# A change to a kernel

A Trainium2 kernel in raw Bass. Each change is traced through the code before it is run; then its result is given, and at the end why.

## The inputs

From the reference program:

~~~python
kernel_name = 'mk_adj_ffn_d1_adj_r2_51ba83'
~~~

The reference program's inputs, by name, type and shape:

~~~text
x: float32 [10000, 128]
adj: float32 [10000, 10000]
L0_gnn_item_feat: float32 [10000, 128]
L0_gnn_W_item: float32 [128, 128]
L0_gnn_b_item: float32 [128]
L0_gnn_W_user: float32 [128, 128]
L0_gnn_b_user: float32 [128]
L0_ffn_gate_w: float32 [128, 8]
L0_ffn_gate_b: float32 [8]
L0_ffn_W1: float32 [8, 128, 256]
L0_ffn_b1: float32 [8, 256]
L0_ffn_W2: float32 [8, 256, 128]
L0_ffn_b2: float32 [8, 128]
~~~

## The kernel

This version passes the check below. Parts that the changes do not touch are left out, as marked.

~~~python
import concourse.bass as bass
from concourse import mybir
from contextlib import ExitStack
import numpy as np
P = 128
N = 10000
D = 128
E = 8
H = 256
HH = H // P
T = 500
NB = N // T
Q = 4
TQ = T // Q
KT = N // P
KREM = N - KT * P
CT = 2
NC = KT // CT
NPOS = NC + 1
RAW = 8
SPL = 4
GT = 3
GD = GT * D
NG = KT // GT
NPAIR = NG // 2
ISLOTS = 5
HBANKS = 4
# ... lines 28 to 33 stand in the diff
    return min(NG + 1, 2 * p // GT + HBANKS) if p >= 0 else 0
def groups_at(p):
    return range(groups_by(p - 1), groups_by(p))
# ... lines 37 to 54 stand in the diff
    ACT = mybir.ActivationFunctionType
    AX = mybir.AxisListType
    with ExitStack() as ctx:
        def sb(name, shape, dt=fp32):
            return ctx.enter_context(nc.sbuf_tensor(name, shape, dt))
        def bank(name):
            return ctx.enter_context(nc.psum_tensor(name, [P, 512], fp32))
# ... lines 62 to 73 stand in the diff
        gate_b_sb = sb("gate_b_sb", [P, Q * E])
# ... lines 75 to 93 stand in the diff
        xr_sb = sb("xr_sb", [P, Q * D])
        xt_sb = sb("xt_sb", [P, Q * D])
        stats_sb = [sb(f"stats_sb{n}", [TQ, Q * 6]) for n in range(2)]
# ... lines 97 to 103 left out
        sum_sb = sb("sum_sb", [TQ, Q])
        inv_sb = sb("inv_sb", [TQ, Q])
# ... lines 106 to 142 stand in the diff
        lo_ready = sem("lo_ready")
        adj_used = sem("adj_used")
# ... lines 145 to 152 left out
        u_kept = sem("u_kept")
        u_dense = sem("u_dense")
# ... lines 155 to 161 stand in the diff
        t_var = sem("t_var")
        t_rstd = sem("t_rstd")
        t_normed = sem("t_normed")
        t_back = sem("t_back")
        xn_hi_ready = sem("xn_hi_ready")
        xn_ready = sem("xn_ready")
        xn_lo_ready = sem("xn_lo_ready")
        logits_done = sem("logits_done")
        gate_step = sem("gate_step")
        shift_ready = sem("shift_ready")
        exp_ready = sem("exp_ready")
# ... lines 173 to 189 stand in the diff
            return ap.bitcast(fp32)
# ... lines 191 to 210 stand in the diff
                if c >= ISLOTS:
                    sp.wait_ge(h_product, 2 * (c - ISLOTS) + 2)
# ... lines 213 to 230 stand in the diff
                sp.dma_start(x_sb[:, :], xT[i]).then_inc(x_landed, 16)
            for p in range(NPOS):
# ... lines 233 to 235 left out
                    load_items(p // 3 + 2)
                load_step(0, p)
# ... lines 238 to 244 stand in the diff
                        sp.wait_ge(u_turned, i)
                        load_xr(i)
# ... lines 247 to 258 stand in the diff
            def user(i):
                pool.wait_ge(u_var, i + 1)
                nc.gpsimd.tensor_tensor(rstd_sb[0][:, :], var_sb[0][:, :], power_sb[:, :], ALU.pow).then_inc(u_rstd, 1)
            def tail(i):
                pool.wait_ge(t_var, i)
# ... lines 264 to 281 stand in the diff
            def h_hi_group(g):
                if g < NG:
# ... lines 284 to 296 stand in the diff
                n, odd = divmod(p - W_SPLIT, 2)
                if p >= W_SPLIT and odd == 0 and n < len(weight_parts):
                    hi, _, landed = weight_parts[n]
                    if n < len(w1_pieces):
                        act.wait_ge(const_landed, N_CONST)
                    else:
                        act.wait_ge(w2_landed[n - len(w1_pieces)], 16)
                    nc.scalar.activation(hi, landed, ACT.Copy).then_inc(w_hi_ready, 1)
            def user(i, p):
                if p == A_USER:
                    act.wait_ge(u_turned, i + 1)
                    nc.scalar.activation(xn_sb[:, :], ps_x[:, 0:T], ACT.Copy).then_inc(u_kept, 1)
            def tail(i, p):
# ... lines 310 to 359 stand in the diff
                    split_hi(i, p)
                    if not with_tail:
                        for g in groups_split_at(p):
                            h_hi_group(g)
                        weights(p)
                    if with_tail:
                        tail(i, p)
                    if with_finish:
                        experts(i - 1, p + NPOS)
                        if p == A_STORE:
                            finish(i)
                    if with_tail:
# ... lines 372 to 378 stand in the diff
            for p in range(NPOS):
                tail(NB, p)
# ... lines 381 to 386 left out
            finish(NB + 1)
            act.wait_ge(stored, 16 * NB)
# ... lines 389 to 407 stand in the diff
                                        ALU.subtract).then_inc(h_ready, 1)
            def h_lo_group(g):
# ... lines 410 to 434 stand in the diff
                last.then_inc(stats_done, 1)
                dve.wait_ge(stats_done, count)
                nc.vector.memset(var_sb[n][:, :], 0.0).then_inc(var_clear, 1)
                for q in range(Q):
                    last = nc.vector.bn_aggr(mv_sb[n][:, q * 2:(q + 1) * 2], stats_sb[n][:, q * 6:(q + 1) * 6])
                last.then_inc(moments_done, 1)
                dve.wait_ge(moments_done, count)
                nc.vector.tensor_scalar(var_sb[n][:, :], quarters(mv_sb[n][:, :], 2)[:, :, 1], EPS, None,
                                        ALU.add).then_inc(var_done, 1)
            def normalise(n, out, rows, done):
                for q in range(Q):
                    last = nc.vector.tensor_scalar(out[:, q * D:(q + 1) * D], rows[:, q * D:(q + 1) * D],
                                                   mv_sb[n][:, 2 * q:2 * q + 1], rstd_sb[n][:, q:q + 1],
                                                   ALU.subtract, ALU.mult)
                last.then_inc(done, 1)
            def user(i, p):
                if p == V_USTATS:
                    dve.wait_ge(xr_landed, i * 16 + 16)
                    moments(0, xr_sb[0:TQ, :], u_stats, u_moments, u_var, i + 1)
                if p == V_UNORM:
                    dve.wait_ge(u_rstd, i + 1)
                    normalise(0, xr_sb[0:TQ, :], xr_sb[0:TQ, :], u_normed)
            def tail(i, p):
# ... lines 458 to 475 stand in the diff
                prob = quarters(prob_sb[:, :], E)
                if p == V_LOGITS:
                    dve.wait_ge(logits_done, i)
                    nc.vector.tensor_tensor(logit_sb[:, :], ps_g[0:TQ, 0:Q * E], gate_b_sb[0:TQ, :], ALU.add).then_inc(gate_step, 1)
# ... lines 480 to 482 left out
                    nc.vector.tensor_tensor(quarters(shift_sb[:, :], E), by_e, top_sb[:, :].unsqueeze(2).to_broadcast([TQ, Q, E]),
                                            ALU.subtract).then_inc(shift_ready, 1)
# ... lines 485 to 501 left out
                if p == V_RANK:
                    dve.wait_ge(gate_step, step + 7)
                    nc.vector.tensor_tensor(quarters(eq_sb, E * E), quarters(eq_sb, E * E),
                                            before_sb[0:TQ, :].unsqueeze(1).to_broadcast([TQ, Q, E * E]),
                                            ALU.mult).then_inc(gate_step, 1)
                    dve.wait_ge(gate_step, step + 8)
                    nc.vector.tensor_tensor(gt_sb, gt_sb, eq_sb, ALU.add).then_inc(gate_step, 1)
                if p == V_WEIGHT:
                    dve.wait_ge(gate_step, step + 9)
                    nc.vector.tensor_reduce(rank_sb[:, :], gt_sb.rearrange("p (c f) -> p c f", f=E),
                                            AX.X, ALU.add).then_inc(rank_ready, 1)
# ... lines 513 to 545 stand in the diff
                    if not with_tail:
                        for g in groups_split_at(p):
                            h_lo_group(g)
                        weights(p)
                    if with_tail:
# ... lines 551 to 558 stand in the diff
            one_pass(0, False, False)
            one_pass(1, True, False)
            with dve.Fori(2, NB) as i:
                one_pass(i, True, True)
# ... lines 563 to 574 stand in the diff
            def h_group(g):
                b, c, half = g % HBANKS, g // 2, g % 2
                tiles = GT if g < NG else 1
                if half == 0:
                    pe.wait_ge(item_landed[c % ISLOTS], 16 * (c // ISLOTS + 1))
                if g >= HBANKS:
                    pe.wait_ge(h_ready, g - HBANKS + 1)
                for k in range(tiles):
                    at = half * GD + k * P
# ... lines 584 to 591 stand in the diff
                    h_group(g)
                pe.wait_ge(h_ready, min((CT * p + CT - 1) // GT, NG) + 1 if p < NC else NG + 1)
# ... lines 594 to 601 stand in the diff
                    m_hi = a_hi[q][:, c * T:(c + 1) * T]
# ... lines 603 to 609 stand in the diff
                    last = nc.tensor.transpose(ps_x[:, q * TQ:(q + 1) * TQ], rows[0:TQ, q * D:(q + 1) * D],
                                               ident_sb[0:TQ, 0:TQ])
                last.then_inc(done, 1)
# ... lines 613 to 635 stand in the diff
                    pe.wait_ge(x1_ready, i)
                    for q in range(Q):
                        last = nc.tensor.transpose(ps_v[0:TQ, q * D:(q + 1) * D], x1_sb[:, q * TQ:(q + 1) * TQ],
                                                   ident_sb[:, :])
                    last.then_inc(t_turned, 1)
                if p == T_BACK:
                    pe.wait_ge(t_normed, i)
# ... lines 643 to 649 left out
                if p == T_TRANS:
                    pe.wait_ge(cw_ready, i)
                    for q in range(Q):
                        last = nc.tensor.transpose(ps_g[0:E, q * TQ:(q + 1) * TQ], cw_sb[:, q * E:(q + 1) * E],
                                                   ident_sb[0:TQ, 0:TQ])
                    last.then_inc(cwT_done, 1)
            def experts(i, p):
                if p in STARTS:
                    e = STARTS.index(p)
# ... lines 659 to 687 stand in the diff
                        pe.wait_ge(relu_ready, i)
                    if not with_tail:
                        h_for(p)
                    if not with_tail and p == U_DENSE:
                        pe.wait_ge(const_landed, N_CONST)
                    adj_step(i, p)
                    if with_tail:
                        tail(i, p)
                    if with_finish:
                        experts(i - 1, p + NPOS)
                    if with_tail:
# ... lines 699 to 705 stand in the diff
            for p in range(NPOS):
                tail(NB, p)
# ... lines 708 to 711 left out
def kernel(x, adj, L0_gnn_item_feat, L0_gnn_W_item, L0_gnn_b_item, L0_gnn_W_user, L0_gnn_b_user, L0_ffn_gate_w,
# ... lines 713 to 717 left out
    x, adj, item, w_item, b_item, w_user, b_user, gate_w, gate_b, w1, b1, w2, b2 = (
        _np.asarray(a) for a in (x, adj, L0_gnn_item_feat, L0_gnn_W_item, L0_gnn_b_item, L0_gnn_W_user, L0_gnn_b_user,
# ... lines 720 to 739 stand in the diff
        "b_user": b_user.reshape(D, 1),
        "gate_w": gate_w,
        "gate_b_rows": _np.broadcast_to(_np.tile(gate_b, Q), (P, Q * E)),
# ... lines 743 to 752 stand in the diff
    args = [nc.dram_tensor(name, a.shape, _mybir.dt.from_np(a.dtype), kind="ExternalInput").ap()
            for name, a in arrays.items()]
# ... lines 755 to 758 left out
~~~

## The check

Each version is built for the chip and then run in the instruction-level simulator with its race detector on. The run must end, and the outputs must be finite and agree with the reference within bounds. A version can fail by a data race, a semaphore race, a deadlock, NaN or inf, wrong values, a read of memory that it has not written, or a refusal by the build. The simulator fills memory that was never written with NaN and refuses most reads of bytes that still belong to an earlier tile. The race detector takes semaphore waits and drains, with what follows from them, as order. Queue order serves between TensorE's matmuls and transposes, except in the row-tile case below; on another engine it does not order a compute instruction's write after an earlier compute instruction's read, whatever the distance. It also counts as data races, when nothing orders them, two engines on one PSUM bank and 32-partition quadrant, reads included; two matmuls from different row tiles of one tiling mode into one bank and quadrant; and two Pool instructions in which different Q7 cores both read or both write the same 16 partitions, the cores being counted from each operand's start partition. A wait on an engine's compute instruction covers its earlier compute instructions. Most reads of SBUF or PSUM bytes last written under another tensor's name are refused, padding included.

## Change 1, to the kernel above

~~~diff
--- before.py
+++ after.py
@@ -28,6 +28,8 @@
 EPS = 1e-5
 LO_ROW = 32
 GS = 9
+LO_REST = 2 * LO_ROW
+REST = LO_REST + KREM
 assert NC * CT == KT and NG * GT == KT and NPAIR * 2 == NG
 assert NPOS % RAW == 0 and NPOS % SPL == 0
 def groups_by(p):
@@ -37,18 +39,24 @@
 HLAG = 3
 def groups_split_at(p):
     return groups_at(0) if p == 0 else groups_at(p - HLAG) if p > HLAG else ()
-T_TURN, T_BACK, T_GATE, T_TRANS = 2, 10, 13, 23
+T_TURN, T_BACK, T_GATE, T_TRANS = 2, 9, 14, 23
 U_TURN, U_DENSE = 35, 38
-STARTS = (27, 31, 35, 39, 44, 49, 54, 59)
-NSPLIT = 6
-DOWN = [8 if e < NSPLIT else 6 for e in range(E)]
+STARTS = tuple(range(14, 14 + 5 * E, 5))
+DOWNS = tuple(p + 8 for p in STARTS)
+SCALES = (32, 34, 37, 40, 45, 50, 55, 60)
+ADDS = tuple(p + 1 for p in SCALES)
+SPREADS = 4
+S_SPREAD = (34, 34, 34, 35, 40, 45, 49, 54)
 W_SPLIT = 16
-AHEAD = 2
-A_RELU, A_TOKEN, A_NORM, A_EXP, A_SPLIT, A_SPREAD, A_STORE, A_KEEP, A_USER, A_FFN, A_SCALED = 2, 5, 12, 17, 25, 26, 31, 37, 38, 4, 6
-V_X1, V_STATS, V_NORM, V_LO, V_FINISH, V_USTATS, V_UNORM, V_FFN, V_SCALED = 2, 7, 9, 25, 29, 12, 34, 4, 7
-V_LOGITS, V_PROB, V_COMPARE, V_RANK, V_WEIGHT, V_SPREAD = 16, 18, 20, 21, 22, 26
+A_RELU, A_NORM, A_XN, A_EXP, A_SPREAD, A_SEND, A_STORE, A_USER, A_FFN, A_SCALED = 2, 11, 13, 17, 26, 27, 30, 38, 4, 6
+V_X1, V_STATS, V_NORM, V_LO, V_USTATS, V_UNORM, V_SCALED = 2, 5, 8, 12, 13, 34, 7
+V_LOGITS, V_PROB, V_COMPARE, V_RANK, V_WEIGHT = 16, 18, 20, 21, 22
+P_TAIL, P_USER = 6, 14
+def since(engine, semaphore, count):
+    if not isinstance(count, int) or count > 0:
+        engine.wait_ge(semaphore, count)
 def build(nc, adj_main, adj_rem, xT, xR, itemT, item_rem, w_itemT, b_item, w_userT, b_user, gate_w,
-          gate_b_rows, w1, b1, w2, b2, ident, before, pick, outT):
+          gate_b_rows, w1, b1, w2, b2, ident, before, outT):
     fp32 = mybir.dt.float32
     fp32r = mybir.dt.float32r
     ALU = mybir.AluOpType
@@ -62,12 +70,11 @@
         def sem(name):
             return ctx.enter_context(nc.semaphore(name))
         h_hi = sb("h_hi", [P, (KT + 1) * D], fp32r)
-        h_lo = sb("h_lo", [P, (KT + 1) * D], fp32r)
+        h_lo = sb("h_lo", [P, KT * D], fp32r)
         with ExitStack() as whole:
             raw = [whole.enter_context(nc.sbuf_tensor(f"raw{s}", [P, CT * T], fp32)) for s in range(RAW)]
         a_lo = [sb(f"a_lo{s}", [P, CT * T], fp32r) for s in range(RAW)]
         a_hi = [sb(f"a_hi{s}", [P, CT * T], fp32r) for s in range(SPL)]
-        w_item_sb = sb("w_item_sb", [P, D])
         w_user_sb = sb("w_user_sb", [P, D])
         b_user_sb = sb("b_user_sb", [P, 1])
         gate_w_sb = sb("gate_w_sb", [P, E])
@@ -75,19 +82,16 @@
         w1_hi = sb("w1_hi", [P, E * H], fp32r)
         w1_lo = sb("w1_lo", [P, E * H], fp32r)
         b1_sb = sb("b1_sb", [P, E * HH])
-        w2_hi = sb("w2_hi", [P, NSPLIT * HH * D], fp32r)
-        w2_lo = sb("w2_lo", [P, NSPLIT * HH * D], fp32r)
-        w2_sb = sb("w2_sb", [P, (E - NSPLIT) * HH * D])
-        b2_hi = sb("b2_hi", [P, D], fp32r)
-        b2_lo = sb("b2_lo", [P, D], fp32r)
+        w2_hi = sb("w2_hi", [P, E * HH * D], fp32r)
+        w2_lo = sb("w2_lo", [P, E * HH * D], fp32r)
+        b2_sb = sb("b2_sb", [P, E])
         ident_sb = sb("ident_sb", [P, P])
         before_sb = sb("before_sb", [P, E * E])
-        pick_sb = sb("pick_sb", [P, E * P], fp32r)
         power_sb = sb("power_sb", [TQ, Q])
         x_sb = sb("x_sb", [P, T])
         r_sb = sb("r_sb", [P, T])
         x1_sb = sb("x1_sb", [P, T])
-        x1_kept = sb("x1_kept", [P, T])
+        o_sb = sb("o_sb", [P, T])
         xn_sb = sb("xn_sb", [P, T])
         xn_hi = sb("xn_hi", [P, T], fp32r)
         xn_lo = sb("xn_lo", [P, T], fp32r)
@@ -106,37 +110,41 @@
         prob_sb = sb("prob_sb", [TQ, Q * E])
         rank_sb = sb("rank_sb", [TQ, Q * E])
         cw_sb = sb("cw_sb", [TQ, Q * E])
-        cw_parts = sb("cw_parts", [P, T], fp32r)
-        g_sb = [sb(f"g_sb{j}", [P, T]) for j in range(HH)]
+        cwT_sb = sb("cwT_sb", [E, T])
+        with ExitStack() as whole:
+            g_sb = [[whole.enter_context(nc.sbuf_tensor(f"g_sb{s}_{j}", [P, T], fp32)) for j in range(HH)] for s in range(2)]
+        g_lo = [[sb(f"g_lo{s}_{j}", [P, T], fp32r) for j in range(HH)] for s in range(2)]
         with ExitStack() as first_pass:
             items = [first_pass.enter_context(nc.sbuf_tensor(f"items{s}", [P, 2 * GD], fp32)) for s in range(ISLOTS)]
-        gs_hi = [[sb(f"gs_hi{s}_{j}", [P, T], fp32r) for j in range(HH)] for s in range(2)]
-        gs_sb = [sb(f"gs_sb{j}", [P, T]) for j in range(HH)]
-        gs_lo = [sb(f"gs_lo{j}", [P, T], fp32r) for j in range(HH)]
-        o_sb = r_sb
+            w_item_sb = first_pass.enter_context(nc.sbuf_tensor("w_item_sb", [P, D], fp32))
+            ones_sb = first_pass.enter_context(nc.sbuf_tensor("ones_sb", [P, P], fp32r))
+            bias_rows = first_pass.enter_context(nc.sbuf_tensor("bias_rows", [P, GD], fp32r))
+        g_hi = [[sb(f"g_hi{s}_{j}", [P, T], fp32r) for j in range(HH)] for s in range(2)]
+        spread_sb = [sb(f"spread_sb{s}", [P, T]) for s in range(SPREADS)]
+        t_sb = [sb(f"t_sb{s}", [P, T]) for s in range(2)]
+        scales = nc.dram_tensor("scales", (E, T), fp32).ap()
         gt_sb = xt_sb[0:TQ, 0:Q * E * E]
         eq_sb = xt_sb[0:TQ, Q * E * E:2 * Q * E * E]
         acc = bank("acc")
         ps_x = bank("ps_x")
         ps_v = bank("ps_v")
         ps_g = bank("ps_g")
-        ps_w = bank("ps_w")
         ps_z = [bank(f"ps_z{j}") for j in range(HH)]
-        ps_y = bank("ps_y")
-        ps_h = [ps_v, ps_g, ps_w, ps_z[0]]
+        ps_y = [bank(f"ps_y{s}") for s in range(2)]
+        ps_h = [ps_v, ps_g, ps_y[0], ps_z[0]]
         w_item_landed = sem("w_item_landed")
         b_item_landed = sem("b_item_landed")
-        pick_landed = [sem(f"pick_landed{n}") for n in range(2)]
         const_landed = sem("const_landed")
         item_landed = [sem(f"item_landed{s}") for s in range(ISLOTS)]
         bias_hi_ready = sem("bias_hi_ready")
+        rest_ready = sem("rest_ready")
         bias_ready = sem("bias_ready")
         h_product = sem("h_product")
         h_hi_ready = sem("h_hi_ready")
         h_ready = sem("h_ready")
         w_hi_ready = sem("w_hi_ready")
         w_ready = sem("w_ready")
-        w2_landed = [sem(f"w2_landed{n}") for n in range(-(-NSPLIT * HH * D // T))]
+        w2_landed = [sem(f"w2_landed{n}") for n in range(-(-E * HH * D // T))]
         power_ready = sem("power_ready")
         raw_landed = [sem(f"raw_landed{s}") for s in range(RAW)]
         hi_ready = sem("hi_ready")
@@ -155,7 +163,6 @@
         relu_ready = sem("relu_ready")
         x1_ready = sem("x1_ready")
         t_turned = sem("t_turned")
-        xt_ready = sem("xt_ready")
         t_stats = sem("t_stats")
         t_moments = sem("t_moments")
         var_clear = sem("var_clear")
@@ -173,17 +180,16 @@
         rank_ready = sem("rank_ready")
         cw_ready = sem("cw_ready")
         cwT_done = sem("cwT_done")
-        cw_hi_ready = sem("cw_hi_ready")
-        parts_ready = sem("parts_ready")
+        cwT_ready = sem("cwT_ready")
+        cw_stored = sem("cw_stored")
+        spread_landed = [sem(f"spread_landed{s}") for s in range(SPREADS)]
         z_done = sem("z_done")
-        spread_done = sem("spread_done")
         gelu_ready = sem("gelu_ready")
-        gs_ready = sem("gs_ready")
-        gs_hi_ready = sem("gs_hi_ready")
-        gs_lo_ready = sem("gs_lo_ready")
+        g_hi_ready = sem("g_hi_ready")
+        g_lo_ready = sem("g_lo_ready")
         down_done = sem("down_done")
-        kept_ready = sem("kept_ready")
-        out_ready = sem("out_ready")
+        scaled = sem("scaled")
+        added = sem("added")
         stored = sem("stored")
         block = ctx.enter_context(nc.Block())
         def val(ap):
@@ -191,20 +197,20 @@
         def quarters(ap, width):
             return ap.rearrange("p (q c) -> p q c", c=width)
         b_item_raw = xn_sb
-        b2_raw = xt_sb
-        landing = [g_sb[0], g_sb[1], r_sb, x1_sb, x1_kept]
+        landing = [g_sb[0][0], g_sb[0][1], r_sb, x1_sb, o_sb]
+        def expert(i, e):
+            return i * E + (e - E)
         def pieces(width):
             return [(landing[n], at, min(T, width - at)) for n, at in enumerate(range(0, width, T))]
         w1_pieces = pieces(E * H)
-        w2_pieces = pieces(NSPLIT * HH * D)
+        w2_pieces = pieces(E * HH * D)
         weight_parts = [(hi[:, at:at + width], lo[:, at:at + width], landed[:, 0:width])
                         for hi, lo, parts in ((w1_hi, w1_lo, w1_pieces), (w2_hi, w2_lo, w2_pieces))
                         for landed, at, width in parts]
-        pick_parts = [(slice(0, E * P // 2), raw[RAW - 1][:, 0:E * P // 2]), (slice(E * P // 2, E * P), xr_sb[:, 0:E * P // 2])]
         consts = [(ident_sb, ident), (w_user_sb, w_userT), (b_user_sb, b_user), (gate_w_sb, gate_w),
-                  (gate_b_sb, gate_b_rows), (b1_sb, b1), (w2_sb, w2[:, NSPLIT * HH * D:]),
+                  (gate_b_sb, gate_b_rows), (b1_sb, b1), (b2_sb, b2),
                   (before_sb, before)]
-        N_CONST = 16 * (len(consts) + 1 + len(w1_pieces))
+        N_CONST = 16 * (len(consts) + len(w1_pieces))
         @block.sync
         def _(sp):
             def load_items(c):
@@ -213,18 +219,14 @@
                 if c < NPAIR:
                     sp.dma_start(items[c % ISLOTS][:, :], itemT[c]).then_inc(item_landed[c % ISLOTS], 16)
                 else:
-                    sp.dma_start(items[c % ISLOTS][:, 0:KREM], item_rem).then_inc(item_landed[c % ISLOTS], 16)
+                    sp.dma_start(items[c % ISLOTS][:, 0:P], item_rem).then_inc(item_landed[c % ISLOTS], 16)
             def load_step(i, p):
                 s = p % RAW
-                if isinstance(i, int) and i == 0 and p < RAW:
-                    if s == RAW - 1:
-                        sp.wait_ge(bias_ready, 3)
-                else:
-                    sp.wait_ge(adj_used, i * NPOS + (p - RAW + 1))
+                since(sp, adj_used, i * NPOS + (p - RAW + 1))
                 if p < NC:
                     sp.dma_start(raw[s][:, :], adj_main[i, p]).then_inc(raw_landed[s], 16)
                 else:
-                    sp.dma_start(raw[s][0:KREM, 0:T], adj_rem[i]).then_inc(raw_landed[s], 16)
+                    sp.dma_start(raw[s][0:REST, 0:T], adj_rem[i]).then_inc(raw_landed[s], 16)
             def load_xr(i):
                 sp.dma_start(xr_sb[0:TQ, :], xR[i]).then_inc(xr_landed, 16)
             def load_x(i):
@@ -238,7 +240,16 @@
                 if p == RAW:
                     load_xr(0)
                     load_x(0)
-            with sp.Fori(1, NB) as i:
+            def spread(i, p):
+                for e in range(E):
+                    if p != S_SPREAD[e]:
+                        continue
+                    if e == 0:
+                        sp.wait_ge(cw_stored, i * 16)
+                    since(sp, scaled, expert(i, e) - (SPREADS - 1))
+                    sp.dma_start(spread_sb[e % SPREADS][:, :],
+                                 scales[e].partition_broadcast(P)).then_inc(spread_landed[e % SPREADS], 16)
+            def one_pass(i, with_finish):
                 for p in range(NPOS):
                     load_step(i, p)
                     if p == 2:
@@ -247,12 +258,22 @@
                     if p == RAW:
                         sp.wait_ge(x1_ready, i)
                         load_x(i)
+                    if with_finish:
+                        spread(i - 1, p + NPOS)
+                    spread(i, p)
+            one_pass(1, False)
+            with sp.Fori(2, NB) as i:
+                one_pass(i, True)
+            for p in range(NPOS):
+                spread(NB - 1, p + NPOS)
+                spread(NB, p)
+            for p in range(NPOS, 2 * NPOS):
+                spread(NB, p)
         @block.gpsimd
         def _(pool):
             nc.gpsimd.memset(power_sb[:, :], -0.5).then_inc(power_ready, 1)
             for dst, src in consts:
                 pool.dma_start(dst[:, :], src).then_inc(const_landed, 16)
-            pool.dma_start(b2_raw[:, 0:D], b2).then_inc(const_landed, 16)
             for landed, at, width in w1_pieces:
                 pool.dma_start(landed[:, 0:width], w1[:, at:at + width]).then_inc(const_landed, 16)
             pool.wait_ge(power_ready, 1)
@@ -264,18 +285,43 @@
                 nc.gpsimd.tensor_tensor(rstd_sb[1][:, :], var_sb[1][:, :], power_sb[:, :], ALU.pow).then_inc(t_rstd, 1)
             user(0)
             for n, (landed, at, width) in enumerate(w2_pieces):
-                pool.wait_ge(w_ready, 2 + n + 1)
+                pool.wait_ge(w_ready, n + 1)
                 pool.dma_start(landed[:, 0:width], w2[:, at:at + width]).then_inc(w2_landed[n], 16)
-            with pool.Fori(1, NB) as i:
-                tail(i)
-                user(i)
-            tail(NB)
+            def add(i, p):
+                for e in range(E):
+                    if p != ADDS[e]:
+                        continue
+                    pool.wait_ge(scaled, expert(i, e) + 1)
+                    if e == 0:
+                        since(pool, stored, i * 16 - 16)
+                        pool.wait_ge(x1_ready, i)
+                    else:
+                        pool.wait_ge(added, expert(i, e))
+                    nc.gpsimd.tensor_tensor(o_sb[:, :], x1_sb[:, :] if e == 0 else o_sb[:, :], t_sb[e % 2][:, :],
+                                            ALU.add).then_inc(added, 1)
+            def one_pass(i, with_finish):
+                for p in range(NPOS):
+                    if p == P_TAIL:
+                        tail(i)
+                    if p == P_USER:
+                        user(i)
+                    if with_finish:
+                        add(i - 1, p + NPOS)
+                    add(i, p)
+            one_pass(1, False)
+            with pool.Fori(2, NB) as i:
+                one_pass(i, True)
+            for p in range(NPOS):
+                if p == P_TAIL:
+                    tail(NB)
+                add(NB - 1, p + NPOS)
+                add(NB, p)
+            for p in range(NPOS, 2 * NPOS):
+                add(NB, p)
         @block.scalar
         def _(act):
             act.dma_start(b_item_raw[0:1, 0:D], b_item).then_inc(b_item_landed, 16)
             act.dma_start(w_item_sb[:, :], w_itemT).then_inc(w_item_landed, 16)
-            for n, (cols, landed) in enumerate(pick_parts):
-                act.dma_start(landed, pick[:, cols]).then_inc(pick_landed[n], 16)
             def h_hi_part(b, at, rows, cols, product):
                 act.wait_ge(h_product, product)
                 nc.scalar.activation(h_hi[0:rows, at], ps_h[b][0:rows, 0:cols], ACT.Copy).then_inc(h_hi_ready, 1)
@@ -284,13 +330,13 @@
                     h_hi_part(g % HBANKS, slice(g * GD, (g + 1) * GD), P, GD, g + 1)
                 else:
                     act.wait_ge(bias_hi_ready, 1)
-                    h_hi_part(g % HBANKS, slice(KT * D, (KT + 1) * D), KREM, D, g + 1)
+                    h_hi_part(g % HBANKS, slice(KT * D, (KT + 1) * D), REST, D, g + 1)
             def split_hi(i, p):
                 s, q = p % RAW, p % SPL
                 act.wait_ge(raw_landed[s], i * (16 * (NPOS // RAW)) + 16 * (p // RAW + 1))
                 if not (isinstance(i, int) and i == 0 and p < SPL):
                     act.wait_ge(adj_used, i * NPOS + (p - SPL + 1))
-                rows, cols = (P, CT * T) if p < NC else (KREM, T)
+                rows, cols = (P, CT * T) if p < NC else (REST, T)
                 nc.scalar.activation(a_hi[q][0:rows, 0:cols], raw[s][0:rows, 0:cols],
                                      ACT.Copy).then_inc(hi_ready, 1)
             def weights(p):
@@ -310,50 +356,39 @@
                 if p == A_RELU:
                     act.wait_ge(adj_used, i * NPOS)
                     nc.scalar.activation(r_sb[:, :], acc[:, 0:T], ACT.Relu, bias=b_user_sb[:, 0:1]).then_inc(relu_ready, 1)
-                if p == A_TOKEN:
-                    act.wait_ge(t_turned, i)
-                    nc.scalar.activation(xt_sb[0:TQ, :], ps_v[0:TQ, :], ACT.Copy).then_inc(xt_ready, 1)
                 if p == A_NORM:
                     act.wait_ge(t_back, i)
+                    since(act, z_done, (i - 1) * (E * HH))
+                    nc.scalar.activation(xn_hi[:, :], ps_x[:, 0:T], ACT.Copy).then_inc(xn_hi_ready, 1)
+                if p == A_XN:
+                    act.wait_ge(xn_lo_ready, i)
                     nc.scalar.activation(xn_sb[:, :], ps_x[:, 0:T], ACT.Copy).then_inc(xn_ready, 1)
-                if p == A_SPLIT:
-                    act.wait_ge(xn_ready, i)
-                    if not (isinstance(i, int) and i == 1):
-                        act.wait_ge(z_done, i * (E * HH) - E * HH)
-                    nc.scalar.activation(xn_hi[:, :], xn_sb[:, :], ACT.Copy).then_inc(xn_hi_ready, 1)
                 if p == A_EXP:
                     act.wait_ge(shift_ready, i)
                     nc.scalar.activation(exp_sb[:, :], shift_sb[:, :], ACT.Exp).then_inc(exp_ready, 1)
-                if p == A_KEEP:
-                    if not (isinstance(i, int) and i == 1):
-                        act.wait_ge(out_ready, i - 1)
-                        act.wait_ge(stored, i * 16 - 16)
-                    act.wait_ge(x1_ready, i)
-                    nc.scalar.activation(x1_kept[:, :], x1_sb[:, :], ACT.Copy).then_inc(kept_ready, 1)
                 if p == A_SPREAD:
                     act.wait_ge(cwT_done, i)
-                    nc.scalar.activation(cw_parts[0:E, :], ps_g[0:E, 0:T], ACT.Copy).then_inc(cw_hi_ready, 1)
+                    since(act, cw_stored, i * 16 - 16)
+                    nc.scalar.activation(cwT_sb[:, :], ps_g[0:E, 0:T], ACT.Copy).then_inc(cwT_ready, 1)
+                if p == A_SEND:
+                    act.wait_ge(cwT_ready, i)
+                    since(act, scaled, expert(i, 0))
+                    act.dma_start(scales, cwT_sb[:, :]).then_inc(cw_stored, 16)
             def experts(i, p):
                 if p - A_FFN in STARTS:
                     e = STARTS.index(p - A_FFN)
-                    if not (isinstance(i, int) and i == 1 and e == 0):
-                        if 0 < e <= NSPLIT:
-                            act.wait_ge(gs_lo_ready, i * (NSPLIT * HH) + HH * (e - NSPLIT))
-                        else:
-                            act.wait_ge(gs_ready, i * (E * HH) + HH * (e - E))
+                    since(act, down_done, expert(i, e) - 1)
                     for j in range(HH):
                         act.wait_ge(z_done, i * (E * HH) + (HH * (e - E) + j + 1))
-                        nc.scalar.activation(g_sb[j][:, :], ps_z[j][:, 0:T], ACT.Gelu,
+                        nc.scalar.activation(g_sb[e % 2][j][:, :], ps_z[j][:, 0:T], ACT.Gelu,
                                              bias=b1_sb[:, e * HH + j:e * HH + j + 1]).then_inc(gelu_ready, 1)
-                if p - A_SCALED in STARTS[:NSPLIT]:
+                if p - A_SCALED in STARTS:
                     e = STARTS.index(p - A_SCALED)
-                    if not (isinstance(i, int) and i == 1 and e < 2):
-                        act.wait_ge(down_done, i * E + (e - E - 1))
                     for j in range(HH):
-                        act.wait_ge(gs_ready, i * (E * HH) + (HH * (e - E) + j + 1))
-                        nc.scalar.activation(gs_hi[e % 2][j][:, :], g_sb[j][:, :], ACT.Copy).then_inc(gs_hi_ready, 1)
+                        act.wait_ge(gelu_ready, i * (E * HH) + (HH * (e - E) + j + 1))
+                        nc.scalar.activation(g_hi[e % 2][j][:, :], g_sb[e % 2][j][:, :], ACT.Copy).then_inc(g_hi_ready, 1)
             def finish(i):
-                act.wait_ge(out_ready, i - 1)
+                act.wait_ge(added, expert(i, 0))
                 act.dma_start(outT[i - 2], o_sb[:, :]).then_inc(stored, 16)
             def one_pass(i, with_tail, with_finish):
                 for p in range(NPOS):
@@ -372,7 +407,7 @@
                         experts(i, p)
                     user(i, p)
             one_pass(0, False, False)
-            act.wait_ge(w_ready, len(weight_parts) + 2)
+            act.wait_ge(w_ready, len(weight_parts))
             one_pass(1, True, False)
             with act.Fori(2, NB) as i:
                 one_pass(i, True, True)
@@ -389,19 +424,18 @@
         @block.vector
         def _(dve):
             nc.vector.memset(val(h_hi[:, KT * D:]), 0.0)
-            nc.vector.memset(val(h_lo[:, KT * D:]), 0.0)
-            nc.vector.memset(val(cw_parts[:, :]), 0.0).then_inc(bias_hi_ready, 1)
+            nc.vector.memset(val(bias_rows[:, :]), 0.0)
+            nc.vector.memset(val(ones_sb[:, :]), 0.0).then_inc(bias_hi_ready, 1)
+            dve.wait_ge(bias_hi_ready, 1)
+            nc.vector.memset(val(ones_sb[0:1, :]), 1.0)
+            nc.vector.memset(val(ones_sb[LO_ROW:LO_ROW + 1, :]), 1.0)
             dve.wait_ge(b_item_landed, 16)
-            dve.wait_ge(bias_hi_ready, 1)
             bias = b_item_raw[0:1, 0:D].unsqueeze(1).to_broadcast([1, GT, D])
-            row_hi = quarters(cw_parts[0:1, 0:GD], D)
+            row_hi = quarters(bias_rows[0:1, 0:GD], D)
             nc.vector.tensor_copy(row_hi, bias).then_inc(bias_hi_ready, 1)
             dve.wait_ge(bias_hi_ready, 2)
-            nc.vector.tensor_tensor(quarters(cw_parts[LO_ROW:LO_ROW + 1, 0:GD], D), bias, val(row_hi),
+            nc.vector.tensor_tensor(quarters(bias_rows[LO_ROW:LO_ROW + 1, 0:GD], D), bias, val(row_hi),
                                     ALU.subtract).then_inc(bias_ready, 1)
-            for n, (cols, landed) in enumerate(pick_parts):
-                dve.wait_ge(pick_landed[n], 16)
-                nc.vector.tensor_copy(pick_sb[:, cols], landed).then_inc(bias_ready, 1)
             def h_lo_part(b, at, rows, cols, ready):
                 dve.wait_ge(h_hi_ready, ready)
                 nc.vector.tensor_tensor(h_lo[0:rows, at], ps_h[b][0:rows, 0:cols], val(h_hi[0:rows, at]),
@@ -410,25 +444,25 @@
                 if g < NG:
                     h_lo_part(g % HBANKS, slice(g * GD, (g + 1) * GD), P, GD, g + 1)
                 else:
-                    h_lo_part(g % HBANKS, slice(KT * D, (KT + 1) * D), KREM, D, g + 1)
+                    dve.wait_ge(h_hi_ready, g + 1)
+                    rest = h_hi[LO_REST:REST, KT * D:(KT + 1) * D]
+                    nc.vector.tensor_tensor(rest, ps_h[g % HBANKS][LO_REST:REST, 0:D], val(rest),
+                                            ALU.subtract).then_inc(h_ready, 1)
             def split_lo(i, p):
                 s, q = p % RAW, p % SPL
                 dve.wait_ge(hi_ready, i * NPOS + (p + 1))
-                rows, cols = (P, CT * T) if p < NC else (KREM, T)
-                nc.vector.tensor_tensor(a_lo[s][0:rows, 0:cols], raw[s][0:rows, 0:cols],
-                                        val(a_hi[q][0:rows, 0:cols]), ALU.subtract).then_inc(lo_ready, 1)
+                whole, high = raw[s][:, :], a_hi[q][:, :]
+                low = a_lo[s][:, :]
+                if p == NC:
+                    whole, high = (t[LO_ROW:LO_ROW + KREM, 0:T] for t in (raw[s], a_hi[q]))
+                    low = high
+                nc.vector.tensor_tensor(low, whole, val(high), ALU.subtract).then_inc(lo_ready, 1)
             def weights(p):
                 n, odd = divmod(p - W_SPLIT, 2)
                 if p >= W_SPLIT and odd == 1 and n < len(weight_parts):
                     hi, lo, landed = weight_parts[n]
                     dve.wait_ge(w_hi_ready, n + 1)
                     nc.vector.tensor_tensor(lo, landed, val(hi), ALU.subtract).then_inc(w_ready, 1)
-                if p == W_SPLIT:
-                    dve.wait_ge(const_landed, N_CONST)
-                    nc.vector.tensor_copy(b2_hi[:, :], b2_raw[:, 0:D]).then_inc(w_ready, 1)
-                    dve.wait_ge(w_ready, 1)
-                    nc.vector.tensor_tensor(b2_lo[:, :], b2_raw[:, 0:D], val(b2_hi[:, :]),
-                                            ALU.subtract).then_inc(w_ready, 1)
             def moments(n, rows, stats_done, moments_done, var_done, count):
                 for q in range(Q):
                     last = nc.vector.bn_stats(stats_sb[n][:, q * 6:(q + 1) * 6], rows[:, q * D:(q + 1) * D])
@@ -458,18 +492,17 @@
                 if p == V_X1:
                     dve.wait_ge(relu_ready, i)
                     dve.wait_ge(x_landed, i * 16)
-                    if not (isinstance(i, int) and i == 1):
-                        dve.wait_ge(kept_ready, i - 1)
+                    since(dve, added, expert(i, 0) - (E - 1))
                     nc.vector.tensor_tensor(x1_sb[:, :], x_sb[:, :], r_sb[:, :], ALU.add).then_inc(x1_ready, 1)
                 if p == V_STATS:
-                    dve.wait_ge(xt_ready, i)
-                    moments(1, xt_sb[0:TQ, :], t_stats, t_moments, t_var, i)
+                    dve.wait_ge(t_turned, i)
+                    moments(1, ps_v[0:TQ, :], t_stats, t_moments, t_var, i)
                 if p == V_NORM:
                     dve.wait_ge(t_rstd, i)
-                    normalise(1, xt_sb[0:TQ, :], xt_sb[0:TQ, :], t_normed)
+                    normalise(1, xt_sb[0:TQ, :], ps_v[0:TQ, :], t_normed)
                 if p == V_LO:
                     dve.wait_ge(xn_hi_ready, i)
-                    nc.vector.tensor_tensor(xn_lo[:, :], xn_sb[:, :], val(xn_hi[:, :]), ALU.subtract).then_inc(xn_lo_ready, 1)
+                    nc.vector.tensor_tensor(xn_lo[:, :], ps_x[:, 0:T], val(xn_hi[:, :]), ALU.subtract).then_inc(xn_lo_ready, 1)
                 step = i * GS - GS
                 by_e = quarters(logit_sb[:, :], E)
                 exp_by_e = quarters(exp_sb[:, :], E)
@@ -513,33 +546,22 @@
                     dve.wait_ge(rank_ready, i)
                     nc.vector.scalar_tensor_tensor(out=cw_sb[:, :], in0=rank_sb[:, :], scalar=1.5, in1=prob_sb[:, :],
                                                    op0=ALU.is_lt, op1=ALU.mult).then_inc(cw_ready, 1)
-                if p == V_SPREAD:
-                    dve.wait_ge(cw_hi_ready, i)
-                    nc.vector.tensor_tensor(cw_parts[LO_ROW:LO_ROW + E, :], ps_g[0:E, 0:T], val(cw_parts[0:E, :]),
-                                            ALU.subtract).then_inc(parts_ready, 1)
             def experts(i, p):
-                if p - V_FFN in STARTS:
-                    e = STARTS.index(p - V_FFN)
-                    dve.wait_ge(spread_done, i * E + (e + 1 - E))
-                    if e > NSPLIT:
-                        dve.wait_ge(down_done, i * E + (e - E))
+                if p - V_SCALED in STARTS:
+                    e = STARTS.index(p - V_SCALED)
                     for j in range(HH):
-                        dve.wait_ge(gelu_ready, i * (E * HH) + (HH * (e - E) + j + 1))
-                        scaled = g_sb[j] if e < NSPLIT else gs_sb[j]
-                        nc.vector.tensor_tensor(scaled[:, :], ps_w[:, 0:T], g_sb[j][:, :],
-                                                ALU.mult).then_inc(gs_ready, 1)
-                if p - V_SCALED in STARTS[:NSPLIT]:
-                    e = STARTS.index(p - V_SCALED)
-                    if not (isinstance(i, int) and i == 1 and e == 0):
-                        dve.wait_ge(down_done, i * E + (e - E))
-                    for j in range(HH):
-                        dve.wait_ge(gs_hi_ready, i * (NSPLIT * HH) + (HH * (e - NSPLIT) + j + 1))
-                        nc.vector.tensor_tensor(gs_lo[j][:, :], g_sb[j][:, :], val(gs_hi[e % 2][j][:, :]),
-                                                ALU.subtract).then_inc(gs_lo_ready, 1)
-            def finish(i):
-                dve.wait_ge(down_done, i * E - E)
-                dve.wait_ge(kept_ready, i - 1)
-                nc.vector.tensor_tensor(o_sb[:, :], ps_y[:, 0:T], x1_kept[:, :], ALU.add).then_inc(out_ready, 1)
+                        dve.wait_ge(g_hi_ready, i * (E * HH) + (HH * (e - E) + j + 1))
+                        nc.vector.tensor_tensor(g_lo[e % 2][j][:, :], g_sb[e % 2][j][:, :], val(g_hi[e % 2][j][:, :]),
+                                                ALU.subtract).then_inc(g_lo_ready, 1)
+                for e in range(E):
+                    if p != SCALES[e]:
+                        continue
+                    dve.wait_ge(down_done, expert(i, e) + 1)
+                    dve.wait_ge(spread_landed[e % SPREADS], i * (16 * E // SPREADS) + 16 * (e // SPREADS + 1 - E // SPREADS))
+                    since(dve, added, expert(i, e) - 1)
+                    nc.vector.scalar_tensor_tensor(out=t_sb[e % 2][:, :], in0=ps_y[e % 2][:, 0:T], scalar=b2_sb[:, e:e + 1],
+                                                   in1=spread_sb[e % SPREADS][:, :], op0=ALU.add,
+                                                   op1=ALU.mult).then_inc(scaled, 1)
             def one_pass(i, with_tail, with_finish):
                 for p in range(NPOS):
                     split_lo(i, p)
@@ -551,8 +573,6 @@
                         tail(i, p)
                     if with_finish:
                         experts(i - 1, p + NPOS)
-                        if p == V_FINISH:
-                            finish(i)
                     if with_tail:
                         experts(i, p)
                     user(i, p)
@@ -563,12 +583,9 @@
             for p in range(NPOS):
                 tail(NB, p)
                 experts(NB - 1, p + NPOS)
-                if p == V_FINISH:
-                    finish(NB)
                 experts(NB, p)
             for p in range(NPOS, 2 * NPOS):
                 experts(NB, p)
-            finish(NB + 1)
         @block.tensor
         def _(pe):
             pe.wait_ge(w_item_landed, 16)
@@ -584,8 +601,8 @@
                     nc.tensor.matmul(ps_h[b][:, k * D:(k + 1) * D], items[c % ISLOTS][:, at:at + P],
                                      w_item_sb[:, :], start=(k == 0), stop=False)
                 if g == 0:
-                    pe.wait_ge(bias_ready, 2)
-                nc.tensor.matmul(ps_h[b][:, 0:tiles * D], pick_sb[:, 0:P], cw_parts[:, 0:tiles * D],
+                    pe.wait_ge(bias_ready, 1)
+                nc.tensor.matmul(ps_h[b][:, 0:tiles * D], ones_sb[:, :], bias_rows[:, 0:tiles * D],
                                  start=False, stop=True).then_inc(h_product, 1)
             def h_for(p):
                 for g in groups_at(p):
@@ -594,8 +611,11 @@
             def adj_step(i, p):
                 q = p % SPL
                 pe.wait_ge(lo_ready, i * NPOS + (p + 1))
-                tiles = CT if p < NC else 1
-                for c in range(tiles):
+                if p == NC:
+                    nc.tensor.matmul(acc[:, 0:T], h_hi[:, KT * D:(KT + 1) * D], a_hi[q][:, 0:T],
+                                     start=False, stop=True).then_inc(adj_used, 1)
+                    return
+                for c in range(CT):
                     k = p * CT + c
                     w_hi = h_hi[:, k * D:(k + 1) * D]
                     w_lo = h_lo[:, k * D:(k + 1) * D]
@@ -603,7 +623,7 @@
                     m_lo = a_lo[p % RAW][:, c * T:(c + 1) * T]
                     nc.tensor.matmul(acc[:, 0:T], w_hi, m_hi, start=(k == 0), stop=False)
                     nc.tensor.matmul(acc[:, 0:T], w_hi, m_lo, start=False, stop=False)
-                    last = nc.tensor.matmul(acc[:, 0:T], w_lo, m_hi, start=False, stop=(k == KT))
+                    last = nc.tensor.matmul(acc[:, 0:T], w_lo, m_hi, start=False, stop=False)
                 last.then_inc(adj_used, 1)
             def back(rows, done):
                 for q in range(Q):
@@ -613,23 +633,21 @@
             def user(i, p):
                 if p == U_TURN:
                     pe.wait_ge(u_normed, i + 1)
+                    since(pe, xn_ready, i)
                     back(xr_sb, u_turned)
                 if p == U_DENSE:
                     pe.wait_ge(u_kept, i + 1)
                     nc.tensor.matmul(acc[:, 0:T], w_user_sb[:, :], xn_sb[:, :], start=False, stop=False).then_inc(u_dense, 1)
             def down(i, e):
+                since(pe, scaled, expert(i, e) - 1)
                 for j in range(HH):
-                    if e < NSPLIT:
-                        pe.wait_ge(gs_lo_ready, i * (NSPLIT * HH) + (HH * (e - NSPLIT) + j + 1))
-                        cols = slice((e * HH + j) * D, (e * HH + j + 1) * D)
-                        nc.tensor.matmul(ps_y[:, 0:T], w2_hi[:, cols], gs_hi[e % 2][j][:, :], start=False, stop=False)
-                        nc.tensor.matmul(ps_y[:, 0:T], w2_hi[:, cols], gs_lo[j][:, :], start=False, stop=False)
-                        last = nc.tensor.matmul(ps_y[:, 0:T], w2_lo[:, cols], gs_hi[e % 2][j][:, :], start=False, stop=False)
-                    else:
-                        pe.wait_ge(gs_ready, i * (E * HH) + (HH * (e - E) + j + 1))
-                        n = (e - NSPLIT) * HH + j
-                        last = nc.tensor.matmul(ps_y[:, 0:T], w2_sb[:, n * D:(n + 1) * D], gs_sb[j][:, :], start=False,
-                                         stop=(e == E - 1 and j == HH - 1))
+                    pe.wait_ge(g_lo_ready, i * (E * HH) + (HH * (e - E) + j + 1))
+                    cols = slice((e * HH + j) * D, (e * HH + j + 1) * D)
+                    hi, lo = g_hi[e % 2][j][:, :], g_lo[e % 2][j][:, :]
+                    y = ps_y[e % 2][:, 0:T]
+                    nc.tensor.matmul(y, w2_hi[:, cols], hi, start=(j == 0), stop=False)
+                    nc.tensor.matmul(y, w2_hi[:, cols], lo, start=False, stop=False)
+                    last = nc.tensor.matmul(y, w2_lo[:, cols], hi, start=False, stop=(j == HH - 1))
                 last.then_inc(down_done, 1)
             def tail(i, p):
                 if p == T_TURN:
@@ -659,29 +677,15 @@
                     if e == 0:
                         pe.wait_ge(xn_hi_ready, i)
                         pe.wait_ge(xn_lo_ready, i)
-                    if not (isinstance(i, int) and i == 1 and e == 0):
-                        pe.wait_ge(gelu_ready, i * (E * HH) + HH * (e - E))
                     for j in range(HH):
+                        since(pe, gelu_ready, i * (E * HH) + (HH * (e - E) + j - 1))
                         at = e * H + j * P
                         nc.tensor.matmul(ps_z[j][:, 0:T], w1_hi[:, at:at + P], xn_hi[:, :], start=True, stop=False)
                         nc.tensor.matmul(ps_z[j][:, 0:T], w1_hi[:, at:at + P], xn_lo[:, :], start=False, stop=False)
                         nc.tensor.matmul(ps_z[j][:, 0:T], w1_lo[:, at:at + P], xn_hi[:, :], start=False,
                                          stop=True).then_inc(z_done, 1)
-                    if e == 0:
-                        pe.wait_ge(parts_ready, i)
-                    if not (isinstance(i, int) and i == 1 and e == 0):
-                        pe.wait_ge(gs_ready, i * (E * HH) + HH * (e - E))
-                    nc.tensor.matmul(ps_w[:, 0:T], pick_sb[:, e * P:(e + 1) * P], cw_parts[:, :], start=True,
-                                     stop=True).then_inc(spread_done, 1)
-                for e in range(E):
-                    if p != STARTS[e] + DOWN[e]:
-                        continue
-                    if e == 0:
-                        if not (isinstance(i, int) and i == 1):
-                            pe.wait_ge(out_ready, i - 1)
-                        nc.tensor.matmul(ps_y[:, 0:T], b2_hi[:, :], cw_parts[:, :], start=True, stop=False)
-                        nc.tensor.matmul(ps_y[:, 0:T], b2_lo[:, :], cw_parts[:, :], start=False, stop=False)
-                    down(i, e)
+                if p in DOWNS:
+                    down(i, DOWNS.index(p))
             def one_pass(i, with_tail, with_finish):
                 for p in range(NPOS):
                     if p == 0 and with_tail:
@@ -699,7 +703,7 @@
                         experts(i, p)
                     user(i, p)
             one_pass(0, False, False)
-            pe.wait_ge(w_ready, len(weight_parts) + 2)
+            pe.wait_ge(w_ready, len(weight_parts))
             one_pass(1, True, False)
             with pe.Fori(2, NB) as i:
                 one_pass(i, True, True)
@@ -720,20 +724,19 @@
                                  L0_ffn_gate_w, L0_ffn_gate_b, L0_ffn_W1, L0_ffn_b1, L0_ffn_W2, L0_ffn_b2))
     eye = _np.eye(P, dtype=_np.float32)
     before = _np.tril(_np.ones((E, E), _np.float32), -1)
-    pick = _np.zeros((P, E, P), _np.float32)
-    for e in range(E):
-        pick[e, e] = pick[LO_ROW + e, e] = 1.0
-    b2_rows = _np.zeros((P, D), _np.float32)
-    b2_rows[0:E] = b2
-    b2_rows[LO_ROW:LO_ROW + E] = b2
     blocks = adj.reshape(NB, T, N)
+    adj_rem = _np.zeros((NB, REST, T), _np.float32)
+    item_rem = _np.zeros((D, P), _np.float32)
+    for at in (0, LO_ROW, LO_REST):
+        adj_rem[:, at:at + KREM] = blocks[:, :, KT * P:].transpose(0, 2, 1)
+        item_rem[:, at:at + KREM] = item[KT * P:].T
     arrays = {
         "adj_main": blocks[:, :, :KT * P].reshape(NB, T, NC, CT, P).transpose(0, 2, 4, 3, 1).reshape(NB, NC, P, CT * T),
-        "adj_rem": blocks[:, :, KT * P:].transpose(0, 2, 1),
+        "adj_rem": adj_rem,
         "xT": x.reshape(NB, T, D).transpose(0, 2, 1),
         "xR": x.reshape(NB, Q, TQ, D).transpose(0, 2, 1, 3).reshape(NB, TQ, Q * D),
         "itemT": item[:KT * P].reshape(NPAIR, 2 * GT * P, D).transpose(0, 2, 1),
-        "item_rem": item[KT * P:].T,
+        "item_rem": item_rem,
         "w_itemT": w_item.T,
         "b_item": b_item.reshape(1, D),
         "w_userT": w_user.T,
@@ -743,10 +746,9 @@
         "w1": w1.transpose(1, 0, 2).reshape(D, E * H),
         "b1": b1.reshape(E * HH, P).T,
         "w2": w2.reshape(E * HH, P, D).transpose(1, 0, 2).reshape(P, E * HH * D),
-        "b2": b2_rows,
+        "b2": b2.T,
         "ident": eye,
         "before": _np.broadcast_to(before.reshape(-1), (P, E * E)),
-        "pick": pick.reshape(P, E * P),
     }
     arrays = {f"in_{name}": _np.ascontiguousarray(a) for name, a in arrays.items()}
     nc = _bacc.Bacc("TRN2", target_bir_lowering=False, num_devices=1)
~~~

### Trace

**Step 1. The diff, hunk by hunk.**
- Constants: LO_REST = 64, REST = 64 + 16 = 80. New schedule: STARTS 14..49 by 5, DOWNS 22..57, SCALES, ADDS, S_SPREAD, `since`.
- Buffers: `h_lo` loses a block. `w2` is fully split. `g_lo` overlays `g_sb`. `g_hi`, `spread_sb`, `t_sb` overlay `items`, `w_item_sb`, `ones_sb`, `bias_rows`. `scales` is in DRAM.
- Banks: `ps_w` goes and `ps_y` becomes two, 8 in all.
- SP: `load_step` uses `since`, the remainder load has 80 rows, `spread` is new, and pass 1 is unrolled.
- Pool: a new `add` chain accumulates in `o_sb`.
- ACT: `xn_hi` comes straight from `ps_x`; `cwT_sb` is stored to `scales`; gelu and `g_hi` use two slots.
- DVE: new bias setup, in-place low parts for the remainder, stats from `ps_v`, and scaling into `t_sb`.
- PE: one remainder matmul, new `down`, and new waits.
- Host: tripled remainder rows, `b2.T`, no `pick`.

**Step 2. Is the folded remainder product right?** At p = 39, `a_hi[3]` rows 0-15 and 64-79 hold the high part. DVE overwrites rows 32-47 with `whole - high`. `h_hi` rows 0-15 and 32-47 are high, and rows 64-79 become `ps_h - h_hi`. The sum is hi·hi + hi·lo + lo·hi. Rows 16-31 and 48-63 of `h_hi` hold bias, but the host zeros those adjacency rows. Rows 80-127 are zero from the memset, against finite `a_hi` leftovers from p = 35. The last group needs `items[:, 0:P]`, now loaded in full. The matmul waits `lo_ready`, which follows the in-place write. ACT rewrites `a_hi[3]` at the next p = 3 after `adj_used` ≥ 40i. Values agree.

**Step 3. Bias setup.** `ones_sb` is one in rows 0 and 32 only, after `wait_ge(bias_hi_ready, 1)`. `bias_rows` holds high in row 0 and low in row 32. PE waits `bias_ready` 1, which covers the earlier DVE memsets. Output partition 32 is legal. Memsets through `val` of fp32r tensors already fed matmuls through `cw_parts` and `h_hi`; here zeros and ones are exact.

**Step 4. Removed `const_landed` wait on DVE.** Does DVE read `b2_sb`, `gate_b_sb` or `before_sb` unordered? `dve.wait_ge(w_hi_ready, n + 1)` follows an ACT copy that waited N_CONST = 16·13 = 208, matching 8 + 5 Pool DMAs. PE's `ident_sb` at U_TURN in pass 0 follows `u_normed`, issued at DVE position 34, after that chain. Ordered.

**Step 5. Weights.** 2048 columns give 5 pieces each for w1 and w2, 10 parts, the last DVE part at p = 35. w2 piece n lands after `w_ready` ≥ n + 1. The waits for 10 match.

**Step 6. Overlays.** `g_sb` and `g_lo` have the same order and sizes. PE reads `g_lo` after DVE writes it under that name; DVE and ACT read `g_sb` after gelu. The first-pass region is 15360 + 512 + 512 + 1536 = 17920 bytes, the new one 20000. Writes there start in pass 1, behind `adj_used` or expert semaphores that follow the last PE read.

**Step 7. Space, in bytes per partition.** `h_hi` 40448 + `h_lo` 39936 + `a_lo` 32000 + `a_hi` 16000 = 128384. Weights, consts and power to `power_sb` bring 162708. Seven T tiles give 176708, `xr`/`xt` 180804, small tiles about 181940, `cwT` 183940, `g_lo` 191940, last region 211940. Rounding each tile to 32 bytes adds about 508, giving 212448. The usable space that the Trainium skill gives in its SBUF size table is about 208 KiB. It fits by a few hundred bytes, tight; the small tiles in left-out lines are inferred from use, and the allocator's rounding is not shown.

**Step 8. Normalisation chain.** DVE reads `ps_v` after `t_turned`; the next transposes wait `x1_ready`, a later DVE instruction. On `ps_x`, ACT copies, DVE subtracts after `xn_hi_ready`, and ACT copies again after `xn_lo_ready`, so the two readers never share the bank at once. That matters, since the Trainium skill's PSUM page counts reads against reads as a collision. PE's next write at U_TURN has `since(pe, xn_ready, i)`. `xn_hi` is rewritten after `z_done` ≥ 16(i-1), and `xn_lo` follows it. `xt_sb` reuse as `gt_sb` comes after `t_back` through `xn_hi_ready`.

**Step 9. Expert slots.** z: before `ps_z[j]`, gelu count 16(i-1) + 2(e-1) + j + 1 is needed; the code's 16i + 2(e-8) + j - 1 is equal. Gelu waits `down_done` ≥ expert - 1, the down of e-2, freeing `g_lo`/`g_hi`. `down` waits `scaled` ≥ expert - 1, freeing `ps_y[e % 2]`. `t_sb` waits `added` ≥ expert - 1. `spread_sb` waits `scaled` ≥ expert - 3, the scaling of e-4. Landed counts: i = 1 gives 16 for e = 0 and 32 for e = 4; one DMA per semaphore is in flight.

**Step 10. DRAM and output.** `scales` is overwritten only after `scaled` ≥ 8(i-1), so all prior broadcasts landed. SP reads after `cw_stored` ≥ 16i. `cwT_sb` waits the previous store. `add` e = 0 waits `stored` ≥ 16(i-1) and `x1_ready`; later adds wait `added`. `x1_sb` is rewritten after `added` ≥ 8(i-1) - 7, the first add of the previous block. The store of block i-2 waits 8(i-1) adds. The math is x1 + Σ (y + b2)·weight. Only one tensor input of the scaling is in PSUM.

**Step 11. Can it deadlock?** DVE at 32 waits spread 0, issued by SP at 34. SP there needs `adj_used` 40i + 27, and PE and DVE have passed those steps. Its `cw_stored` needs ACT 27, which needs DVE 20 of the old block. PE at 32 waits `scaled` for e = 0, but its step 32 is already done, so SP proceeds. PE 37 needs DVE 34; ACT 38 needs PE 32; PE 52 needs DVE 45 and SP 40, which needs the scaling at 32. Pool 6 runs `tail` before add 4; DVE 8 needs it, and the add before it needs only DVE 0. Pool 33 needs ACT 30, which needs Pool 21. PE at 0 waits relu at ACT 2, whose loads need counts already met. Every chain goes backwards.

**Step 12. Loop edges.** With i = 2 in `Fori`, the smallest counts are expert(2,0) - 7 = 1 and expert(1,4) - 3 = 1, never negative. For i = 1 the non-positive counts are skipped as integers. The epilogues run spread, add and scale for NB - 1 and NB, and the last store waits 8·NB adds.

**Step 13. Weighing.** No fault was found. The riskiest new access is the `scales` round trip through DRAM, closed by `since(act, scaled, expert(i, 0))` and `sp.wait_ge(cw_stored, i * 16)`. The remaining doubt is the SBUF total and the rounding. The version is expected to build and pass.

Verdict before the run: it passes the check (chance of passing: 82 in 100).

### Result

The version passed the check.

## Why change 1 passed

A near version failed with a data race:

~~~text
PsumBankConflict: PSUM bank conflict (core 0): DVE READ(ps_x) and the earlier Activation READ(ps_x) both use PSUM bank 1, partitions 0-31, and nothing orders them: the earlier instruction is Activation instruction #96 and engine DVE is only synchronized with Activation instructions through #95.
Prior Instruction I-1028 : ACT Activation out=[dt.float32@xn_sb_set:[[500, 128], [1, 500]]] in=[dt.float32@ps_x_set:[[512, 128], [1, 500]], 0, 1, 0] func=ActivationFunctionType.Copy  update:S[xn_ready]++1
[cut]
~~~

From that version to this one:

~~~diff
--- before.py
+++ after.py
@@ -40,5 +40,5 @@
 def groups_split_at(p):
     return groups_at(0) if p == 0 else groups_at(p - HLAG) if p > HLAG else ()
-T_TURN, T_BACK, T_GATE, T_TRANS = 2, 9, 13, 23
+T_TURN, T_BACK, T_GATE, T_TRANS = 2, 9, 14, 23
 U_TURN, U_DENSE = 35, 38
 STARTS = tuple(range(14, 14 + 5 * E, 5))
@@ -49,5 +49,5 @@
 S_SPREAD = (34, 34, 34, 35, 40, 45, 49, 54)
 W_SPLIT = 16
-A_RELU, A_NORM, A_XN, A_EXP, A_SPREAD, A_SEND, A_STORE, A_USER, A_FFN, A_SCALED = 2, 11, 12, 17, 26, 27, 30, 38, 4, 6
+A_RELU, A_NORM, A_XN, A_EXP, A_SPREAD, A_SEND, A_STORE, A_USER, A_FFN, A_SCALED = 2, 11, 13, 17, 26, 27, 30, 38, 4, 6
 V_X1, V_STATS, V_NORM, V_LO, V_USTATS, V_UNORM, V_SCALED = 2, 5, 8, 12, 13, 34, 7
 V_LOGITS, V_PROB, V_COMPARE, V_RANK, V_WEIGHT = 16, 18, 20, 21, 22
@@ -362,4 +362,5 @@
                     nc.scalar.activation(xn_hi[:, :], ps_x[:, 0:T], ACT.Copy).then_inc(xn_hi_ready, 1)
                 if p == A_XN:
+                    act.wait_ge(xn_lo_ready, i)
                     nc.scalar.activation(xn_sb[:, :], ps_x[:, 0:T], ACT.Copy).then_inc(xn_ready, 1)
                 if p == A_EXP:
@@ -633,5 +634,4 @@
                 if p == U_TURN:
                     pe.wait_ge(u_normed, i + 1)
-                    since(pe, xn_lo_ready, i)
                     since(pe, xn_ready, i)
                     back(xr_sb, u_turned)
~~~

The tight spot is PSUM bank `ps_x` after the back transposes. It has three readers in turn: ACT's copy into `xn_hi`, DVE's `nc.vector.tensor_tensor(xn_lo[:, :], ps_x[:, 0:T], ...)`, and ACT's second copy into `xn_sb`. DVE waits `xn_hi_ready`, which orders it behind the first ACT read only. The second ACT read is kept off the bank by `act.wait_ge(xn_lo_ready, i)`.

The near version lacked that line. Its message names I-1028, the copy into `xn_sb` that increments `xn_ready`, against a DVE read of `ps_x`; the only DVE read of `ps_x` in the printed code is the `xn_lo` subtraction. DVE was synchronized with Activation only through #95, while the copy is #96. Its `since(pe, xn_lo_ready, i)` guarded only PE's later write. In this version that wait can go, because `xn_ready` now follows `xn_lo_ready`.

The deciding rule is in the message and in the Trainium skill's PSUM page: two engines on one bank and quadrant collide, reads included, and the page reports wrong data on trn2 for colliding reads. The near version on a chip: not run.

The trace in hindsight. Step 8 decided it: it lists the three `ps_x` accesses in order and rests the case on the `xn_lo_ready` wait, the very line that the near version lacked. Step 13 ranks the `scales` round trip as riskiest, but the `ps_x` reads were already closed.

Recounting bears out the chain at PE 52 in step 11. The `scaled` wait of the down at PE 52 (e = 6) is for e = 4, scaled at DVE 45; DVE 50 scales e = 5, which the down at PE 57 waits for. The chain goes backwards, so the conclusion stands. Step 7 sums to 211940 bytes, and its estimate of 212448 leaves a few hundred below the usable space of about 208 KiB. It rested on left-out small tiles and a guessed rounding; the passed build settles that the space suffices, not the exact margin. Step 11's deadlock doubt is settled for the simulated run.

To carry over. When a change makes ACT and DVE both read a matmul or transpose result straight from one PSUM bank, check every pair of reads for a semaphore wait, including a second read by the first engine after the other engine's read.
